# A change to a kernel

A Trainium2 kernel in raw Bass. Each change is traced through the code before it is run; then its result is given, and at the end why.

## The inputs

From the reference program:

~~~python
kernel_name = 'mk_decoder_postln_d1_seqx_r8_305cf8'
~~~

The reference program's inputs, by name, type and shape:

~~~text
x: float32 [2, 512, 128]
ctx_1024: float32 [2, 154, 128]
L0_attn_Wq: float32 [128, 128]
L0_attn_Wk: float32 [128, 128]
L0_attn_Wv: float32 [128, 128]
L0_attn_Wo: float32 [128, 128]
L0_attn_bo: float32 [128]
L0_xattn_Wq: float32 [128, 128]
L0_xattn_bq: float32 [128]
L0_xattn_Wk: float32 [128, 128]
L0_xattn_bk: float32 [128]
L0_xattn_Wv: float32 [128, 128]
L0_xattn_bv: float32 [128]
L0_xattn_Wo: float32 [128, 128]
L0_xattn_bo: float32 [128]
L0_ffn_gate_w: float32 [15, 128]
L0_ffn_fc1_w: float32 [15, 256, 128]
L0_ffn_fc1_b: float32 [15, 256]
L0_ffn_geglu_mult: float32 [15, 128]
L0_ffn_fc2_w: float32 [15, 128, 128]
L0_ffn_fc2_b: float32 [15, 128]
L0_ffn_s_fc1_w: float32 [512, 128]
L0_ffn_s_fc1_b: float32 [512]
L0_ffn_s_geglu_mult: float32 [256]
L0_ffn_s_fc2_w: float32 [128, 256]
L0_ffn_s_fc2_b: float32 [128]
~~~

## The kernel

This version passes the check below. Parts that the changes do not touch are left out, as marked.

~~~python
from contextlib import ExitStack
import concourse.bass as bass
from concourse import mybir
F32 = mybir.dt.float32
F32R = mybir.dt.float32r
BF16 = mybir.dt.bfloat16
ALU = mybir.AluOpType
ACT = mybir.ActivationFunctionType
AX = mybir.AxisListType
P = 128
D = 128
B, N = 2, 512
NT = B * N // P
TPB = N // P
H, DH = 16, 8
NS = 154
C2 = NS - P
QA = N - NS
QB0 = QA - 2 * P
QB = P - QB0
G = 4
E = 15
U = 17
LNEPS = 1e-5
EPS = 1e-6
NEG = -1e10
PAD = -3e38
# ... lines 28 to 38 stand in the diff
        def sb(name, shape, dt=F32):
            return ctx.enter_context(nc.sbuf_tensor(name, shape, dt))
        def sem(name):
            return ctx.enter_context(nc.semaphore(name))
        bank = [ctx.enter_context(nc.psum_tensor(f"bank{i}", [P, 512], F32)) for i in range(8)]
# ... lines 44 to 49 left out
        maskS = sb("maskS", [P, P], BF16)
        maskT = sb("maskT", [P, P], BF16)
# ... lines 52 to 58 stand in the diff
        wqs_sb = sb("wqs_sb", [P, G, P])
        wks_sb = sb("wks_sb", [P, G, P])
        bqk_sb = sb("bqk_sb", [P, 2, G])
        wv_sb = sb("wv_sb", [P, D])
# ... lines 63 to 82 stand in the diff
        mv = sb("mv", [P, NT, 2])
        lnv = sb("lnv", [P, NT])
        rstd = sb("rstd", [P, NT])
        x1 = sb("x1", [P, NT, D])
        x1b = osb[:].rearrange("p i t d -> p (i t) d")
        epsc = sb("epsc", [P, 1])
        vx = sb("vx", [P, B, 2, D])
        va = sb("va", [P, B, 2, H, 32])
# ... lines 91 to 97 left out
        hisk = sb("hisk", [P, G, B * NS], F32R)
        hisq = hisk
# ... lines 100 to 102 left out
        mA = sb("mA", [P, B, H])
        mB = sb("mB", [P, B, H])
        mmA = sb("mmA", [P, G, P])
# ... lines 106 to 114 stand in the diff
        rstd2 = sb("rstd2", [P, NT])
        y2 = x_sb
        x2 = xb
        x2hi = sb("x2hi", [P, B, N], F32R)
        x2lo = sb("x2lo", [P, B, N], F32R)
        ghi = sb("ghi", [P, 16], F32R)
        glo = sb("glo", [P, 16], F32R)
        LG = E + 5
        lg = sb("lg", [P, NT, LG])
        top = sb("top", [P, NT, 8])
        vals = sb("vals", [P, NT, 8])
        rep = sb("rep", [P, NT, LG])
        sel = sb("sel", [P, NT, E])
        dl = sb("dl", [P, NT, E])
        el = sb("el", [P, NT, E])
        em = sb("em", [P, NT, E])
        zs = sb("zs", [P, NT])
        s3 = sb("s3", [P, NT])
        dn = sb("dn", [P, NT])
        rd = sb("rd", [P, NT])
# ... lines 135 to 145 stand in the diff
        a = eq
        yT = qT
        st3 = sb("st3", [P, NT, 6])
# ... lines 149 to 157 stand in the diff
                 "kst_mm kst_full kst_his ks_ready qst_mm qst_full qst_his qs_ready x1T_mm x1T_ready "
                 "s_mm m_ready mhi_ready mlo_ready mt_mm sT_mm p_ready pv_mm oraw_ready db_mm rdx_ready "
# ... lines 160 to 166 stand in the diff
        block = ctx.enter_context(nc.Block())
        PAIRS = [(2, 3), (6, 7), (0, 1), (4, 5)]
        POS = {t: 2 * i + j for i, pr in enumerate(PAIRS) for j, t in enumerate(pr)}
# ... lines 170 to 174 left out
        X2BANK = [1, 7]
        LGBANK = [0, 6]
# ... lines 177 to 194 stand in the diff
                after.setdefault(n, []).append(step)
            return after
# ... lines 197 to 206 stand in the diff
        def slot(k):
            return k // G, k % G
        @block.sync
        def _(sp):
            sp.dma_start(wA_sb[:], wA).then_inc(S["ld_wA"], 16)
            sp.dma_start(ctx_sb[:], ctxT).then_inc(S["ld_ctx"], 16)
            sp.dma_start(wv_sb[:], wv).then_inc(S["ld_wv"], 16)
            sp.dma_start(wks_sb[:], wks).then_inc(S["ld_wks"], 16)
            sp.dma_start(bqk_sb[:, 0, :], bqs).then_inc(S["ld_bias"], 16)
            sp.dma_start(bqk_sb[:, 1, :], bks).then_inc(S["ld_bias"], 16)
            for i, v in enumerate((boA, bv, boX)):
                sp.dma_start(bo_bc[:, i, :], v.partition_broadcast(P)).then_inc(S["ld_bias"], 16)
            sp.dma_start(x_sb[:], x.rearrange("b (k p) d -> p (b k) d", p=P)).then_inc(S["ld_x"], 16)
            sp.dma_start(wqs_sb[:], wqs).then_inc(S["ld_wqs"], 16)
            sp.dma_start(wo_sb[:], wo).then_inc(S["ld_wo"], 16)
            sp.dma_start(wop_sb[:], wop).then_inc(S["ld_wop"], 16)
            sp.dma_start(gate_sb[:, 0:E], gateT).then_inc(S["ld_gate"], 16)
# ... lines 224 to 231 stand in the diff
            for s in range(B):
                if s:
# ... lines 234 to 247 stand in the diff
                sp.dma_start(out.rearrange("b (k p) d -> p (b k) d", p=P)[:, t:t + 2, :],
                             res[:, 2 * i:2 * i + 2, :]).then_inc(S["stored"], 16)
            sp.wait_ge(S["stored"], 64)
        @block.tensor
        def _(pe):
            mm = nc.tensor.matmul
            pe.wait_ge(S["ld_wA"], 16)
            pe.wait_ge(S["ld_xT0"], 16)
            for t in range(NT):
                if t == TPB:
                    pe.wait_ge(S["ld_xT1"], 16)
# ... lines 259 to 262 left out
            for b in range(B):
                mm(bank[4 + b][:], wA_sb[:, 0:D], xT_sb[:, b * N:(b + 1) * N], start=True, stop=True).then_inc(S["q_mm"], 1)
# ... lines 265 to 356 left out
            def scores(n):
                b, c = n // 8, CHUNKS[n % 8]
                bk = bank[sbank(n)]
# ... lines 360 to 389 left out
            def scores_T(n):
                b, c = divmod(n, 8)
                bk = bank[2 + n % 2]
# ... lines 393 to 412 left out
            def pv(b, u):
# ... lines 414 to 418 left out
                for w in range(G):
                    k = G * u + w
                    mm(o[32 * w:32 * w + 32, :], va[:, b, 0, k, :], pT1[:, b, k, :], start=(u % 2 == 0), stop=False,
                       skip_group_check=True, tile_position=(0, 32 * w))
                for w in range(G):
                    k = G * u + w
                    r = mm(o[32 * w:32 * w + 32, P:NS], va[0:C2, b, 1, k, :], pT2[0:C2, b, k, :], start=False, stop=True,
                           skip_group_check=True, tile_position=(0, 32 * w))
# ... lines 427 to 435 left out
            def wo_x(b):
# ... lines 437 to 457 left out
            def router(s):
# ... lines 459 to 470 left out
            def comb_transposes(s):
# ... lines 472 to 498 left out
            for c in range(8):
# ... lines 500 to 502 left out
                if c == XC:
                    comb_transposes(0)
# ... lines 505 to 508 left out
                if c == XJ:
                    wo_x(0)
                if c >= 3 and c % 2:
# ... lines 512 to 536 stand in the diff
            def gated_bias(s):
                pe.wait_ge(S["cT_ready"], s + 1)
                pe.wait_ge(S["ld_small"], 48)
                mm(bank[OUTBANK[s]][:], b2_sb[:], combT[:, s, :], start=False, stop=False, skip_group_check=True)
            def y_transposes(s):
                for k in range(TPB):
                    if k % 2 == 0:
# ... lines 544 to 558 stand in the diff
            pe.wait_ge(S["c_ident16"], 2)
            residual(0)
            gated_bias(0)
# ... lines 562 to 570 stand in the diff
            pool.memset(vsb[:, :, P:P + 1], 1.0).then_inc(S["c_misc"], 1)
            pool.memset(mcol[:], 1.0 / NS).then_inc(S["c_misc"], 1)
            pool.memset(epsc[:], LNEPS).then_inc(S["c_misc"], 1)
            pool.memset(headmask[:], 1.0).then_inc(S["c_headmask"], 1)
            pool.memset(ident[:], 0.0).then_inc(S["c_zero"], 1)
            pool.wait_ge(S["c_headmask"], 1)
            hm = headmask[:].rearrange("p (h d) -> p h d", d=DH)
            pool.affine_select(out=hm, in_=hm, compare_op=ALU.is_ge, fill=0.0, base=0,
                               pattern=[[-DH, H], [0, DH]], channel_multiplier=1).then_inc(S["c_headmask"], 1)
            pool.wait_ge(S["c_headmask"], 2)
            pool.affine_select(out=hm, in_=hm, compare_op=ALU.is_ge, fill=0.0, base=DH - 1,
                               pattern=[[DH, H], [0, DH]], channel_multiplier=-1).then_inc(S["c_headmask"], 1)
            pool.wait_ge(S["c_zero"], 1)
            pool.affine_select(out=ident[:], in_=ident[:], compare_op=ALU.not_equal, fill=1.0, base=0,
                               pattern=[[-1, P]], channel_multiplier=1).then_inc(S["c_ident"], 1)
            pool.memset(mv_t2[:], 0.0).then_inc(S["c_mvt0"], 1)
            pool.wait_ge(S["ld_x"], 16)
# ... lines 588 to 598 left out
            pool.wait_ge(S["c_selD0"], 1)
            sd = selD[:].rearrange("p (w c) -> p w c", c=32)
            pool.affine_select(out=sd, in_=sd, compare_op=ALU.not_equal, fill=1.0, base=-DH,
                               pattern=[[-32, G], [0, 32]], channel_multiplier=1).then_inc(S["c_selD"], 1)
            pool.memset(mmA[:], 0.0).then_inc(S["c_mm0"], 1)
            pool.memset(mmB[:], 0.0).then_inc(S["c_mm0"], 1)
            pool.memset(va[:], 0.0).then_inc(S["c_va0"], 1)
            pool.wait_ge(S["c_va0"], 1)
            pool.memset(va[:, :, :, :, DH:DH + 1], 1.0).then_inc(S["va_ready"], 1)
            pool.wait_ge(S["vx_ready"], 2)
            for b in range(B):
                for c, n in enumerate((P, C2)):
                    pool.tensor_copy(va[0:n, b, c, :, 0:DH].rearrange("p (v g) d -> p v g d", v=G),
                                     vx[0:n, b, c, :].rearrange("p (g v d) -> p v g d", g=G, v=G))                        .then_inc(S["va_ready"], 1)
            for g in range(G):
                pool.wait_ge(S["kst_full"], g + 1)
                pool.wait_ge(S["lomask_ready"], 2)
# ... lines 616 to 626 stand in the diff
                pool.tensor_tensor(y2[:, t, :], x1[:, t, :], cb[:, t // TPB, :], ALU.add).then_inc(S["y2a_ready"], 1)
# ... lines 628 to 659 stand in the diff
            for i in range(4):
                dve.wait_ge(S["ek_done"], i + 1)
# ... lines 662 to 664 left out
                dve.scalar_tensor_tensor(out=ksb[:, 2 * i:2 * i + 2, :],
                                         in0=bank[i][:].rearrange("p (t n) -> p t n", t=2)[:, :, 0:P], scalar=0.0,
                                         in1=ek[:, i, :, :], op0=ALU.max, op1=add_).then_inc(S["k_ready"], 1)
            for b in range(B):
                dve.wait_ge(S["eq_done"], b + 1)
                dve.tensor_scalar(eq[:, b, :], eq[:, b, :], 1.0, None, ALU.min).then_inc(S["eqmin_done"], 1)
                dve.wait_ge(S["eqmin_done"], b + 1)
                dve.scalar_tensor_tensor(out=qT[:, b, :], in0=bank[4 + b][:], scalar=0.0, in1=eq[:, b, :],
                                         op0=ALU.max, op1=add_).then_inc(S["q_ready"], 1)
            dve.wait_ge(S["c_headmask"], 3)
            for b in range(B):
                dve.wait_ge(S["kvs_mm"], b + 1)
# ... lines 677 to 684 left out
            dve.tensor_reduce(lomask[:, 0:1], hw[:, :, 2:4, 0], AX.XY, add_).then_inc(S["lomask_ready"], 1)
            dve.tensor_reduce(lomask[:, 1:2], hw[:, :, 1, 0], AX.X, add_).then_inc(S["lomask_ready"], 1)
# ... lines 687 to 730 left out
            dve.tensor_copy(ident16[:], ident[:]).then_inc(S["c_ident16"], 1)
            dve.tensor_copy(maskS[:], maskf[:, 0, :]).then_inc(S["c_mask16"], 1)
            dve.tensor_copy(maskT[:], maskf[:, 1, :]).then_inc(S["c_mask16"], 1)
# ... lines 734 to 742 left out
            def maxima(n):
                b, c = n // 8, CHUNKS[n % 8]
                bk = bank[sbank(n)]
# ... lines 746 to 749 left out
            def maxima_split(b, part):
                if part:
                    dve.wait_ge(S["mt_mm"], b + 1)
                    for hf in range(2):
                        q = qs[:, 2 * hf:2 * hf + 2, b * NS:(b + 1) * NS]
                        dve.tensor_tensor(q, bank[6 + hf][:, 0:2 * NS].rearrange("p (g n) -> p g n", g=2), q.bitcast(F32), add_)\
                            .then_inc(S["qm_ready"], 1)
                    return
                dve.wait_ge(S["m_ready"], 16 * (b + 1))
                dve.wait_ge(S["c_mm0"], 2)
                if b:
                    dve.wait_ge(S["mt_mm"], 1)
                views = [(t[0:r].rearrange("p g (v c) -> p g v c", v=G), m[0:r, b, :].rearrange("p (v g) -> p g v", v=G))
                         for t, m, r in ((mmA, mA, P), (mmB, mB, QB))]
                for to, m in views:
                    dve.tensor_scalar(to[:, :, :, 3 * DH].bitcast(F32R), m, -1.0, None, mul_).then_inc(S["mhi_ready"], 1)
                for n, (to, m) in enumerate(views):
                    dve.wait_ge(S["mhi_ready"], 2 * b + n + 1)
                    dve.scalar_tensor_tensor(out=to[:, :, :, 3 * DH + 1], in0=m, scalar=-1.0, in1=to[:, :, :, 3 * DH],
                                             op0=mul_, op1=sub_).then_inc(S["mlo_ready"], 1)
            def second_norm(tiles, n0):
                stats(lambda t: y2[:, t, :], st2, mv2, tiles, n0, "st2_done", "mv2_ready")
# ... lines 772 to 789 stand in the diff
                    dve.wait_ge(S["rdx_ready"], 2 * b + hf + 1)
                    dve.tensor_tensor(on[:, b, 2 * hf:2 * hf + 2, QB0:2 * P], oraw[:, b, 2 * hf:2 * hf + 2, :],
                                      rdx[:, b, 2 * hf:2 * hf + 2, :], mul_).then_inc(S["on_ready"], 1)
            def attended(b, apply_=True):
                dve.wait_ge(S["wox_mm"], b + 1)
                dve.wait_ge(S["x1b_ready"], 2 * b + 2)
                t = b * TPB + 2
                dve.tensor_tensor(y2[:, t:t + 2, :], bank[WOXBANK[b]][:, 0:2 * P].rearrange("p (t d) -> p t d", t=2), x1b[:, t:t + 2, :], add_)                    .then_inc(S["y2_ready"], 1)
                dve.wait_ge(S["y2_ready"], b + 1)
                second_norm((t, t + 1), 4 + 2 * b)
                if apply_:
                    second_apply((t, t + 1), 2 + b)
            def x2_split(b):
                dve.wait_ge(S["x2hi_ready"], b + 1)
                dve.tensor_tensor(x2lo[:, b, :], bank[X2BANK[b]][:], x2hi[:, b, :].bitcast(F32), sub_).then_inc(S["x2lo_ready"], 1)
            def gates_logits(b):
                T = slice(b * TPB, (b + 1) * TPB)
                dve.wait_ge(S["lg_mm"], b + 1)
                dve.wait_ge(S["c_lg0"], 2)
                dve.tensor_copy(lg[:, T, 0:E], bank[LGBANK[b]][:, 0:TPB * 16].rearrange("p (t e) -> p t e", e=16)[:, :, 0:E])                    .then_inc(S["lg_ready"], 1)
            def gates(b):
                T = slice(b * TPB, (b + 1) * TPB)
                dve.wait_ge(S["lg_ready"], b + 1)
                for t in range(b * TPB, (b + 1) * TPB):
                    dve.max(top[:, t, :], lg[:, t, 0:E]).then_inc(S["top_ready"], 1)
                dve.wait_ge(S["top_ready"], TPB * (b + 1))
                dve.tensor_copy(vals[:, T, 0:3], top[:, T, 0:3]).then_inc(S["vals_ready"], 1)
                dve.tensor_tensor(dl[:, T, :], lg[:, T, 0:E], top[:, T, 0:1].broadcast_to([P, TPB, E]), sub_).then_inc(S["dl_ready"], 1)
                dve.wait_ge(S["vals_ready"], b + 1)
                for t in range(b * TPB, (b + 1) * TPB):
                    dve.match_replace(rep[:, t, :], vals[:, t, :], lg[:, t, :], PAD).then_inc(S["rep_ready"], 1)
                dve.wait_ge(S["rep_ready"], TPB * (b + 1))
                dve.tensor_tensor(sel[:, T, :], rep[:, T, 0:E], lg[:, T, 0:E], ALU.not_equal).then_inc(S["sel_ready"], 1)
                dve.wait_ge(S["el_ready"], b + 1)
                dve.wait_ge(S["sel_ready"], b + 1)
                dve.tensor_tensor(em[:, T, :], el[:, T, :], sel[:, T, :], mul_).then_inc(S["em_ready"], 1)
                dve.tensor_reduce(zs[:, T], el[:, T, :], AX.X, add_).then_inc(S["zs_ready"], 1)
                dve.wait_ge(S["em_ready"], b + 1)
                dve.tensor_reduce(s3[:, T], em[:, T, :], AX.X, add_).then_inc(S["s3_ready"], 1)
                dve.wait_ge(S["s3_ready"], b + 1)
                dve.wait_ge(S["zs_ready"], b + 1)
                dve.scalar_tensor_tensor(out=dn[:, T], in0=zs[:, T], scalar=1e-20, in1=s3[:, T], op0=mul_, op1=add_)                    .then_inc(S["dn_ready"], 1)
                dve.wait_ge(S["dn_ready"], b + 1)
                dve.reciprocal(rd[:, T], dn[:, T]).then_inc(S["rd_ready"], 1)
                dve.wait_ge(S["rd_ready"], b + 1)
                dve.wait_ge(S["c_comb0"], 1)
                dve.tensor_tensor(comb[:, T, 0:E], em[:, T, :], rd[:, T].unsqueeze(2).broadcast_to([P, TPB, E]), mul_)                    .then_inc(S["comb_ready"], 1)
            for n in range(8):
                maxima(n)
                if n == 4:
# ... lines 840 to 843 left out
                    dve.tensor_tensor(glo[:], gate_sb[:], ghi[:].bitcast(F32), sub_).then_inc(S["g_lo"], 1)
                    dve.tensor_copy(identr[:], ident[:]).then_inc(S["c_ident16"], 1)
# ... lines 846 to 849 left out
            for n in range(9, 16):
                maxima(n)
                if n == XN:
                    dve.wait_ge(S["y2a_ready"], 4)
                    second_norm((0, 1, 4, 5), 0)
                if n == XN + 1:
                    second_apply((0, 1, 4, 5), 1)
            maxima_split(1, 0)
            if XD == 0:
                x2_split(0)
            maxima_split(1, 1)
# ... lines 861 to 873 stand in the diff
            attended(0, apply_=False)
            if XK < 17:
                second_apply((2, 3), 2)
# ... lines 877 to 913 stand in the diff
                src = lambda t: bank[6 + t // TPB][:, (t % TPB) * P:(t % TPB + 1) * P]
                stats(src, st3, mv3, T, 4 * b, "st3_done", "mv3_ready")
            def third_apply(b):
                T = range(b * TPB, (b + 1) * TPB)
# ... lines 918 to 931 stand in the diff
        @block.scalar
        def _(act):
            def A(out, in_, f, **kw):
                return nc.scalar.activation(out, in_, f, **kw)
            for b in range(B):
                act.dma_start(xT_sb[:, b * N:(b + 1) * N], xT[:, b * N:(b + 1) * N]).then_inc(S[f"ld_xT{b}"], 16)
            act.preload_act_table_set("natural_log_exp_and_others")
            for i in range(4):
                o = bank[i][:].rearrange("p (t n) -> p t n", t=2)
                act.wait_ge(S["kv_mm"], i + 1)
                A(ek[:, i, :, :], o[:, :, 0:P], ACT.Exp).then_inc(S["ek_done"], 1)
                A(vsb[:, 2 * i:2 * i + 2, 0:P], o[:, :, P:2 * P], ACT.Copy).then_inc(S["v_ready"], 1)
            for b in range(B):
                act.wait_ge(S["q_mm"], b + 1)
                A(eq[:, b, :], bank[4 + b][:], ACT.Exp).then_inc(S["eq_done"], 1)
            def rsqrt(mv_view, ln_view, rs_view, n, names):
                act.wait_ge(S["c_misc"], 3)
# ... lines 949 to 970 left out
            for b in range(B):
                act.wait_ge(S["x1T_mm"], b + 1)
                A(x1T[:, b, :], bank[4 + b][:, QB0:2 * P], ACT.Copy).then_inc(S["x1T_ready"], 1)
            act.wait_ge(S["mv_ready"], 8)
            rsqrt(var_of(mv, 0), tiles_of(lnv, 0), tiles_of(rstd, 0), 2, ("lnv_done", "rstd_ready"))
            act.wait_ge(S["lomask_ready"], 2)
            for g in range(G):
                act.wait_ge(S["qst_full"], g + 1)
                A(hisq[:, g, :], fullq[:, g, :], ACT.Copy, scale=lomask[:, 0:1]).then_inc(S["qst_his"], 1)
            def probabilities(n):
                b, c = divmod(n, 8)
                bk = bank[2 + n % 2]
                act.wait_ge(S["sT_mm"], n + 1)
                A(pT1[:, b, 2 * c:2 * c + 2, :], bk[:, 0:2 * NS].rearrange("p (h n) -> p h n", h=2), ACT.Exp).then_inc(S["p_ready"], 1)
# ... lines 985 to 990 stand in the diff
                act.wait_ge(S["mv2_ready"], 6 + 2 * b)
                rsqrt(mv2[:, t, 1], lnv2[:, t], rstd2[:, t], 2 + b, ("lnv2_done", "rstd2_ready"))
            def x2_hi(b):
                act.wait_ge(S["x2T_mm"], b + 1)
                A(x2hi[:, b, :], bank[X2BANK[b]][:], ACT.Copy).then_inc(S["x2hi_ready"], 1)
            def gate_exp(b):
                T = slice(b * TPB, (b + 1) * TPB)
                act.wait_ge(S["dl_ready"], b + 1)
                A(el[:, T, :], dl[:, T, :], ACT.Exp).then_inc(S["el_ready"], 1)
            def comb_copy(s):
                act.wait_ge(S["cT_mm"], s + 1)
                A(combT[:, s, :], bank[CBANK[s]][0:16, :], ACT.Copy).then_inc(S["cT_ready"], 1)
            def den_inverse(b):
                for hf in range(2):
# ... lines 1005 to 1007 left out
                    A(rdx[:, b, 2 * hf:2 * hf + 2, :], bank[6 + hf][:, 0:2 * NS].rearrange("p (u n) -> p u n", u=2), ACT.Ln)\
                        .then_inc(S["rln_ready"], 1)
                for hf in range(2):
# ... lines 1011 to 1021 stand in the diff
                    act.wait_ge(S["mv2_ready"], 4)
                    rsqrt(var_of(mv2, 0), tiles_of(lnv2, 0), tiles_of(rstd2, 0), 1, ("lnv2_done", "rstd2_ready"))
                if n == XF:
                    x2_hi(0)
                if n == XG:
                    gate_exp(0)
                if n == XH:
# ... lines 1029 to 1040 stand in the diff
                    den_inverse(0)
                if n == XK:
                    attended_rsqrt(0)
            o_copy(1, 0)
            o_copy(1, 1)
            if XK == 16:
                attended_rsqrt(0)
# ... lines 1048 to 1072 stand in the diff
                act.preload_act_table_set("gelu_and_others")
            def yT_copy():
                act.wait_ge(S["fc2_mm"], U)
                A(yT[:, 0, :], bank[OUTBANK[0]][:], ACT.Copy).then_inc(S["yT0_ready"], 1)
            def third_rsqrt(b):
                t = slice(b * TPB, (b + 1) * TPB)
                act.wait_ge(S["mv3_ready"], 4 * b + 4)
                rsqrt(mv3[:, t, 1], lnv3[:, t], rstd3[:, t], b + 1, ("lnv3_done", "rstd3_ready"))
# ... lines 1081 to 1095 stand in the diff
                A(yT[:, 1, hf], bank[OUTBANK[1]][:, hf], ACT.Copy).then_inc(S["yT1_ready"], 1)
            third_rsqrt(1)
def kernel(**inputs):
# ... lines 1099 to 1101 left out
    I = {k: np.asarray(v) for k, v in inputs.items()}
    c = np.ascontiguousarray
    def stacked(w, last):
# ... lines 1105 to 1141 left out
    comb_dram = nc.dram_tensor("comb_d", (E, B, N), F32, kind="Internal").ap()
    out = nc.dram_tensor("out_d", (B, N, D), F32, kind="ExternalOutput").ap()
    build(nc, comb_dram=comb_dram, out=out, **args)
    r = run(nc, [{n + "_d": v for n, v in arrays.items()}], core_ids=[0])
    return r.results[0]["out_d"]
~~~

## The check

Each version is built for the chip and then run in the instruction-level simulator with its race detector on. The run must end, and the outputs must be finite and agree with the reference within bounds. A version can fail by a data race, a semaphore race, a deadlock, NaN or inf, wrong values, a read of memory that it has not written, or a refusal by the build. The simulator fills memory that was never written with NaN and refuses most reads of bytes that still belong to an earlier tile.

## Change 1, to the kernel above

~~~diff
--- before.py
+++ after.py
@@ -28,11 +28,12 @@
 SCALE = DH ** -0.5
 UPL = 4
 R = 4
-WSPLIT = P
 HK = [0,3,6,1,2,3,6,2,3,6]
 XA, XB, XC, XD, XE, XF, XG, XH, XI, XJ, XK, XL, XM, XN = 6, 11, 6, 1, 0, 6, 11, 14, 1, 7, 16, 6, 5, 11
 LAG = 3
-assert QB == C2 and QB0 + QB == P and U == 1 + UPL * 4
+SHARED = U - E
+WA = 12
+assert QB == C2 and QB0 + QB == P
 def build(nc, x, xT, ctxT, wA, boA, wqs, wks, bqs, bks, wv, bv, wo, wop, boX, gateT, w1T, b1, mult,
           w2T, b2, comb_dram, out):
     with ExitStack() as ctx:
@@ -52,7 +53,9 @@
         lomask = sb("lomask", [P, 2])
         mcol = sb("mcol", [P, 1])
         x_sb = sb("x_sb", [P, NT, D])
-        xT_sb = sb("xT_sb", [P, NT * P])
+        early = sb("early", [P, U * 2 * P + 48])
+        late = sb("late", [P, U * D])
+        xT_sb = early[:, 0:1024]
         wA_sb = sb("wA_sb", [P, 4 * D])
         ctx_sb = sb("ctx_sb", [P, B * NS])
         bo_bc = sb("bo_bc", [P, 3, D])
@@ -63,20 +66,20 @@
         wo_sb = sb("wo_sb", [P, D])
         wop_sb = sb("wop_sb", [P, G, D])
         gate_sb = sb("gate_sb", [P, 16])
-        w1_sb = sb("w1_sb", [P, U, 2 * P])
+        w1_sb = early[:, 0:U * 2 * P].rearrange("p (u n) -> p u n", u=U)
         b1_sb = sb("b1_sb", [P, U, 2])
         mult_sb = sb("mult_sb", [P, U])
-        w2_sb = sb("w2_sb", [P, U, D])
+        w2_sb = late[:].rearrange("p (u n) -> p u n", u=U)
         b2_sb = sb("b2_sb", [16, D])
         ek = sb("ek", [P, 4, 2, P])
-        ksb = sb("ksb", [P, NT, P])
-        vsb = sb("vsb", [P, NT, P + 1])
-        eq = sb("eq", [P, B, N])
-        qT = sb("qT", [P, B, N])
-        bd = sb("bd", [P, B, P + H])
+        ksb = early[:, 1024:2048].rearrange("p (t n) -> p t n", t=NT)
+        vsb = early[:, 2048:3080].rearrange("p (t n) -> p t n", t=NT)
+        eq = late[:, 0:1024].rearrange("p (b n) -> p b n", b=B)
+        qT = late[:, 1024:2048].rearrange("p (b n) -> p b n", b=B)
+        bd = early[:, 4104:4392].rearrange("p (b n) -> p b n", b=B)
         rden = sb("rden", [P, 4, 2, H])
         osb = sb("osb", [P, 4, 2, P])
-        oT = sb("oT", [P, 2, 4, P])
+        oT = early[:, 3080:4104].rearrange("p (h c n) -> p h c n", h=2, c=4)
         xb = sb("xb", [P, NT, D])
         y = sb("y", [P, NT, D])
         st = sb("st", [P, NT, 6])
@@ -106,9 +109,9 @@
         mmB = sb("mmB", [P, G, P])
         pT1 = sb("pT1", [P, B, H, NS])
         pT2 = sb("pT2", [P, B, H, C2])
-        oraw = sb("oraw", [P, B, G, NS])
+        oraw = early[:, 2048:2048 + B * G * NS].rearrange("p (b g n) -> p b g n", b=B, g=G)
         rdx = fullk[:].rearrange("p g (b n) -> p (g b n)", b=B).rearrange("p (b g n) -> p b g n", b=B, g=G)
-        on = sb("on", [P, B, G, 2 * P])
+        on = early[:, 0:2048].rearrange("p (b g n) -> p b g n", b=B, g=G)
         st2 = sb("st2", [P, NT, 6])
         mv2 = sb("mv2", [P, NT, 2])
         lnv2 = sb("lnv2", [P, NT])
@@ -135,11 +138,10 @@
         comb = sb("comb", [P, NT, 16])
         combT = sb("combT", [16, B, N])
         comb_bc = pT1[:].rearrange("p b h n -> p (b h n)")[:, 0:B * UPL * N].rearrange("p (s j n) -> p s j n", s=B, j=UPL)
-        w1hi = sb("w1hi", [P, R, 2 * P], F32R)
-        w1lo = hisk[:].rearrange("p g n -> p (g n)")[:, 0:R * 2 * P].rearrange("p (r n) -> p r n", r=R)
-        w2hi = sb("w2hi", [P, R, D], F32R)
-        w2lo = sb("w2lo", [P, R, D], F32R)
-        b1g = sb("b1g", [P, R])
+        w1hi = sb("w1hi", [P, U, 2 * P], F32R)
+        w1lo = sb("w1lo", [P, U, 2 * P], F32R)
+        w2hi = sb("w2hi", [P, U, D], F32R)
+        w2lo = sb("w2lo", [P, U, D], F32R)
         ahi = stacks[:].rearrange("p a g n -> p (a g n)")[:, 0:R * N].rearrange("p (r n) -> p r n", r=R)
         alo = sb("alo", [P, R, N], F32R)
         gl = ek[:].rearrange("p i t n -> p (i t n)").rearrange("p (s n) -> p s n", s=2)
@@ -149,9 +151,9 @@
         mv3 = sb("mv3", [P, NT, 2])
         lnv3 = sb("lnv3", [P, NT])
         rstd3 = sb("rstd3", [P, NT])
-        res = ksb
-        names = ("ld_xT0 ld_xT1 ld_wA ld_x ld_ctx ld_wks ld_wqs ld_bias ld_wv ld_wo ld_wop ld_gate ld_w1 ld_w2 ld_small "
-                 "b1g_ready c_mm0 c_mvt0 c_on0 c_gate0 c_lg0 c_comb0 c_selD0 lomask_ready y2a_ready yT0_ready yT1_ready c_ident c_ident16 c_headmask qm_ready rln_ready c_selD c_maskf c_mask16 c_misc c_va0 c_zero "
+        res = y
+        names = ("ld_xT0 ld_xT1 ld_wA ld_x ld_ctx ld_wks ld_wqs ld_bias ld_wv ld_wo ld_wop ld_gate ld_w1a ld_w1b ld_w2 ld_small "
+                 "c_mm0 c_mvt0 c_on0 c_gate0 c_lg0 c_comb0 c_selD0 lomask_ready y2a_ready yT0_ready yT1_ready c_ident c_ident16 c_headmask qm_ready rln_ready c_selD c_maskf c_mask16 c_misc c_va0 c_zero "
                  "kv_mm q_mm ek_done ekmin_done k_ready v_ready eq_done eqmin_done q_ready kvs_mm bd_ready bdk_ready "
                  "num_mm den_ready rden_ready o_ready oT_mm oT_ready wo_mm xb_ready y_ready st_done mv_ready lnv_done "
                  "rstd_ready x1_ready x1b_ready vx_mm vx_ready va_ready mean_mm mean_ready mvbc_ready cb_mm cb_ready "
@@ -160,7 +162,7 @@
                  "on_ready wox_mm y2_ready st2_done mv2_ready lnv2_done rstd2_ready x2_ready x2T_mm x2hi_ready x2lo_ready "
                  "g_hi g_lo lg_mm lg_ready top_ready vals_ready rep_ready sel_ready dl_ready el_ready em_ready zs_ready s3_ready dn_ready "
                  "rd_ready comb_ready cT_mm cT_ready comb_stored0 comb_stored1 "
-                 "w1hi_ready w1lo_ready w1glo_ready w2hi_ready w2lo_ready g_mm h_mm gelu_done gc_ready a_ready ahi_ready alo_ready fc2_mm "
+                 "w2m_ready w1hi_ready w1lo_ready w2hi_ready w2lo_ready g_mm h_mm gelu_done gc_ready a_ready ahi_ready alo_ready fc2_mm "
                  "yT_ready yt_mm y3_ready st3_done mv3_ready lnv3_done rstd3_ready res_ready stored").split()
         S = {n: sem(n) for n in names}
         slot_filled = [[sem(f"slot_filled{s}{j}") for j in range(UPL)] for s in range(B)]
@@ -177,18 +179,12 @@
         CBANK = [0, 7]
         WOXBANK = [1, 5]
         OUTBANK = [4, 5]
-        WALK = [(0, 7, False), (7, 15, True), (15, 22, False), (22, 30, True), (30, 2 * U, False)]
-        def walk(engine, item, after={}):
-            for n0, n1, loop in WALK:
-                if not loop:
-                    for n in range(n0, n1):
-                        item(n, n // U, n % U, n)
-                        for step in after.get(n, ()):
-                            step()
-                else:
-                    with engine.Fori(0, (n1 - n0) // UPL) as i:
-                        for j in range(UPL):
-                            item(UPL * i + (n0 + j), n0 // U, UPL * i + (n0 + j - U * (n0 // U)), n0 + j)
+        def after_item(n, after):
+            for step in after.get(n, ()):
+                step()
+        def gated(n):
+            s, u = divmod(n, U)
+            return s * E + u - SHARED + 1
         def hooks(*steps):
             after = {}
             for n, step in steps:
@@ -197,10 +193,6 @@
         def PE_AFTER(wo_x, attended_x2, router, comb_transposes, y_transposes):
             return hooks((HK[0], lambda: wo_x(1)), (HK[1], attended_x2), (HK[2], lambda: router(1)),
                          (15, lambda: comb_transposes(1)), (20, lambda: y_transposes(0)))
-        def back(n, s, u, k):
-            if isinstance(n, int):
-                return n - k, (n - k) // U, (n - k) % U
-            return n - k, s, u - k
         CHUNKS = [0, 2, 4, 6, 1, 3, 5, 7]
         def sbank(n):
             return n % 4 if n < 8 else n % 2
@@ -224,8 +216,13 @@
             sp.dma_start(b1_sb[:], b1).then_inc(S["ld_small"], 16)
             sp.dma_start(mult_sb[:], mult).then_inc(S["ld_small"], 16)
             sp.dma_start(b2_sb[:], b2).then_inc(S["ld_small"], 16)
-            sp.dma_start(w1_sb[:], w1T).then_inc(S["ld_w1"], 16)
+            sp.wait_ge(S["q_mm"], 2)
+            sp.wait_ge(S["kvs_mm"], 2)
+            sp.dma_start(w1_sb[:, 0:WA, :], w1T[:, 0:WA, :]).then_inc(S["ld_w1a"], 16)
+            sp.wait_ge(S["num_mm"], 4)
             sp.dma_start(w2_sb[:], w2T).then_inc(S["ld_w2"], 16)
+            sp.wait_ge(S["wo_mm"], 2)
+            sp.dma_start(w1_sb[:, WA:U, :], w1T[:, WA:U, :]).then_inc(S["ld_w1b"], 16)
             sp.wait_ge(S["cT_ready"], 1)
             sp.dma_start(comb_dram[:, 0, :], combT[0:E, 0, :]).then_inc(S["comb_stored0"], 16)
             sp.wait_ge(S["pv_mm"], 8)
@@ -234,14 +231,11 @@
                     sp.wait_ge(S["cT_ready"], 2)
                     sp.dma_start(comb_dram[:, 1, :], combT[0:E, 1, :]).then_inc(S["comb_stored1"], 16)
                 sp.wait_ge(S[f"comb_stored{s}"], 16)
-                for j in range(1, UPL):
-                    sp.dma_start(comb_bc[:, s, j, :], comb_dram[j - 1, s, :].partition_broadcast(P))\
-                        .then_inc(slot_filled[s][j], 16)
-                with sp.Fori(0, (U - 1) // UPL - 1) as i:
-                    for j in range(UPL):
-                        sp.wait_ge(S["gc_ready"], UPL * i + (j + 2 + U * s))
-                        sp.dma_start(comb_bc[:, s, j, :], comb_dram[bass.ds(UPL * i + (UPL + j - 1), 1), s, :].partition_broadcast(P))\
-                            .then_inc(slot_filled[s][j], 16)
+                for e in range(E):
+                    j = e % UPL
+                    if e >= UPL:
+                        sp.wait_ge(S["gc_ready"], s * E + e - UPL + 1)
+                    sp.dma_start(comb_bc[:, s, j, :], comb_dram[e, s, :].partition_broadcast(P)).then_inc(slot_filled[s][j], 16)
             for i in range(4):
                 sp.wait_ge(S["res_ready"], 2 * (i + 1))
                 t = ORDER2[2 * i]
@@ -512,25 +506,27 @@
                     pv(1, (c - 3) // 2)
             pv(1, 3)
             den_bc(1)
-            def fc1(n, s, r):
-                pe.wait_ge(S["w1hi_ready"], n + 1)
-                pe.wait_ge(S["w1lo_ready"], n + 1)
-                pe.wait_ge(S["w1glo_ready"], n + 1)
+            def fc1(n):
+                s, u = divmod(n, U)
+                if s == 0:
+                    pe.wait_ge(S["w1lo_ready"], u + 1)
                 for part, (c, signal) in enumerate(((slice(P, 2 * P), "g_mm"), (slice(0, P), "h_mm"))):
-                    bk = bank[2 * part + r % 2]
-                    if r >= 2:
+                    bk = bank[2 * part + n % 2]
+                    if n >= 2:
                         pe.wait_ge(S["gelu_done" if part == 0 else "a_ready"], n - 1)
-                    mm(bk[:], w1hi[:, r % R, c], x2hi[:, s, :], start=True, stop=False)
-                    mm(bk[:], w1hi[:, r % R, c], x2lo[:, s, :], start=False, stop=False)
-                    mm(bk[:], w1lo[:, r % R, c], x2hi[:, s, :], start=False, stop=True).then_inc(S[signal], 1)
-            def fc2(n, s, r, last=False):
-                pe.wait_ge(S["w2lo_ready"], n + 1)
+                    mm(bk[:], w1hi[:, u, c], x2hi[:, s, :], start=True, stop=False)
+                    mm(bk[:], w1hi[:, u, c], x2lo[:, s, :], start=False, stop=False)
+                    mm(bk[:], w1lo[:, u, c], x2hi[:, s, :], start=False, stop=True).then_inc(S[signal], 1)
+            def fc2(n):
+                s, u = divmod(n, U)
+                if s == 0:
+                    pe.wait_ge(S["w2lo_ready"], u + 1)
                 pe.wait_ge(S["alo_ready"], n + 1)
                 o = bank[OUTBANK[s]][:]
-                mm(o, w2hi[:, r % R, :], ahi[:, r % R, :], start=False, stop=False, skip_group_check=True)
-                mm(o, w2hi[:, r % R, :], alo[:, r % R, :], start=False, stop=False, skip_group_check=True)
-                i = mm(o, w2lo[:, r % R, :], ahi[:, r % R, :], start=False, stop=last, skip_group_check=True)
-                i.then_inc(S["fc2_mm"], 1)
+                mm(o, w2hi[:, u, :], ahi[:, n % R, :], start=False, stop=False, skip_group_check=True)
+                mm(o, w2hi[:, u, :], alo[:, n % R, :], start=False, stop=False, skip_group_check=True)
+                mm(o, w2lo[:, u, :], ahi[:, n % R, :], start=False, stop=(u == U - 1), skip_group_check=True)\
+                    .then_inc(S["fc2_mm"], 1)
             def residual(s):
                 mm(bank[OUTBANK[s]][:], identr[:], x2hi[:, s, :], start=True, stop=False, skip_group_check=True)
                 mm(bank[OUTBANK[s]][:], identr[:], x2lo[:, s, :], start=False, stop=False, skip_group_check=True)
@@ -544,15 +540,6 @@
                         pe.wait_ge(S[f"yT{s}_ready"], 1 + (s * k) // 2)
                     r = nc.tensor.transpose(bank[6 + s][:, k * P:(k + 1) * P], yT[:, s, k * P:(k + 1) * P], ident[:])
                 r.then_inc(S["yt_mm"], 1)
-            def ffn_item(n, s, u, r):
-                if isinstance(n, int) and n % U == 0 and n:
-                    pe.wait_ge(S["y2_ready"], 2)
-                    residual(1)
-                    gated_bias(1)
-                fc1(n, s, r)
-                if r >= LAG:
-                    m, ms, _ = back(n, s, u, LAG)
-                    fc2(m, ms, r - LAG, last=isinstance(m, int) and m == U - 1)
             def attended_x2():
                 x2_transposes(1, 0)
                 x2_transposes(1, 1)
@@ -562,9 +549,17 @@
             pe.wait_ge(S["cT_ready"], 1)
             pe.wait_ge(S["p_ready"], 32)
             pe.wait_ge(S["y2_ready"], 1)
-            walk(pe, ffn_item, PE_AFTER(wo_x, attended_x2, router, comb_transposes, y_transposes))
-            for m in range(2 * U - LAG, 2 * U):
-                fc2(m, 1, m, last=(m == 2 * U - 1))
+            after = PE_AFTER(wo_x, attended_x2, router, comb_transposes, y_transposes)
+            for n in range(2 * U + LAG):
+                if n == U:
+                    pe.wait_ge(S["y2_ready"], 2)
+                    residual(1)
+                    gated_bias(1)
+                if n < 2 * U:
+                    fc1(n)
+                if n >= LAG:
+                    fc2(n - LAG)
+                after_item(n, after)
             y_transposes(1)
         @block.gpsimd
         def _(pool):
@@ -616,11 +611,23 @@
                 pool.tensor_scalar(hisk[:, g, :], fullk[:, g, :], lomask[:, 1:2], None, ALU.mult).then_inc(S["kst_his"], 1)
                 pool.wait_ge(S["kst_his"], g + 1)
                 pool.tensor_tensor(ks[:, g, :], fullk[:, g, :], hisk[:, g, :].bitcast(F32), ALU.subtract)                    .then_inc(S["ks_ready"], 1)
-            pool.memset(on[:], 0.0).then_inc(S["c_on0"], 1)
             pool.memset(gate_sb[:, E:16], 0.0).then_inc(S["c_gate0"], 1)
             pool.memset(lg[:], PAD).then_inc(S["c_lg0"], 1)
             pool.memset(vals[:], PAD).then_inc(S["c_lg0"], 1)
             pool.memset(comb[:, :, E:16], 1.0).then_inc(S["c_comb0"], 1)
+            def w1lo_stage(u):
+                pool.wait_ge(S["w1hi_ready"], min(u // 4, 3) + 1)
+                pool.tensor_tensor(w1lo[:, u, :], w1_sb[:, u, :], w1hi[:, u, :].bitcast(F32), ALU.subtract).then_inc(S["w1lo_ready"], 1)
+            def w2lo_stage(u):
+                pool.wait_ge(S["w2hi_ready"], min(u // 4, 3) + 1)
+                pool.tensor_tensor(w2lo[:, u, :], w2_sb[:, u, :], w2hi[:, u, :].bitcast(F32), ALU.subtract).then_inc(S["w2lo_ready"], 1)
+            pool.wait_ge(S["ld_w2"], 16)
+            pool.wait_ge(S["ld_small"], 48)
+            for u in range(U):
+                pool.tensor_tensor(w2_sb[:, u, :], w2_sb[:, u, :], mult_sb[:, u:u + 1].broadcast_to([P, D]), ALU.mult)\
+                    .then_inc(S["w2m_ready"], 1)
+            for u in range(6):
+                w1lo_stage(u)
             for t in (0, 1, 4, 5):
                 pool.wait_ge(S["cb_ready"], 1)
                 pool.wait_ge(S["x1_ready"], POS[t] + 1)
@@ -628,32 +635,19 @@
             for n, t in enumerate((2, 3, 6, 7)):
                 pool.wait_ge(S["x1_ready"], POS[t] + 1)
                 pool.tensor_tensor(x1b[:, t, :], x1[:, t, :], bo_bc[:, 2, :], ALU.add).then_inc(S["x1b_ready"], 1)
-            def w1lo_stage(n, u, r):
-                pool.wait_ge(S["w1hi_ready"], n + 1)
-                pool.tensor_tensor(w1lo[:, r % R, 0:WSPLIT], w1_sb[:, bass.ds(u, 1), 0:WSPLIT].rearrange("p a n -> p (a n)"),
-                                   w1hi[:, r % R, 0:WSPLIT].bitcast(F32), ALU.subtract).then_inc(S["w1lo_ready"], 1)
-            pool.wait_ge(S["ld_w1"], 16)
-            for n in range(R):
-                w1lo_stage(n, n, n)
-            pool.wait_ge(S["pv_mm"], 8)
-            for s in range(B):
-                pool.memset(comb_bc[:, s, 0, :], 1.0).then_inc(slot_filled[s][0], 16)
-            def pool_item(n, s, u, r):
-                first = isinstance(n, int) and n % U == 0
-                pool.wait_ge(S["gelu_done"], n + 1)
-                static = isinstance(n, int)
-                off = (r - U * s - 1)
-                j = 0 if first else off % UPL
-                fill = 0 if first else (u - 1) // UPL if static else None
-                if static:
-                    pool.wait_ge(slot_filled[s][j], 16 * (fill + 1))
-                else:
-                    pool.wait_ge(slot_filled[s][j], 4 * u - 4 * (j + 1) + 16)
-                pool.tensor_tensor(gl[:, r % 2, :], gl[:, r % 2, :], comb_bc[:, s, j, :], ALU.mult).then_inc(S["gc_ready"], 1)
-                if r >= 2 and (not static or n + 2 < 2 * U):
-                    m, _, mu = back(n, s, u, -2)
-                    w1lo_stage(m, mu, r + 2)
-            walk(pool, pool_item)
+            for u in range(6, U):
+                w1lo_stage(u)
+            pool.wait_ge(S["w1lo_ready"], U)
+            pool.memset(on[:], 0.0).then_inc(S["c_on0"], 1)
+            for u in range(U):
+                w2lo_stage(u)
+            for n in range(2 * U):
+                s, u = divmod(n, U)
+                if u >= SHARED:
+                    e = u - SHARED
+                    pool.wait_ge(S["gelu_done"], n + 1)
+                    pool.wait_ge(slot_filled[s][e % UPL], 16 * (e // UPL + 1))
+                    pool.tensor_tensor(gl[:, n % 2, :], gl[:, n % 2, :], comb_bc[:, s, e % UPL, :], ALU.mult).then_inc(S["gc_ready"], 1)
         @block.vector
         def _(dve):
             sub_, add_, mul_ = ALU.subtract, ALU.add, ALU.mult
@@ -772,18 +766,6 @@
             def second_apply(tiles, n):
                 dve.wait_ge(S["rstd2_ready"], n)
                 apply(x2, lambda t: y2[:, t, :], mv2, rstd2, tiles, "x2_ready")
-            def w1glo_stage(n, u, r):
-                dve.wait_ge(S["w1hi_ready"], n + 1)
-                dve.tensor_tensor(w1lo[:, r % R, WSPLIT:], w1_sb[:, bass.ds(u, 1), WSPLIT:].rearrange("p a n -> p (a n)"),
-                                  w1hi[:, r % R, WSPLIT:].bitcast(F32), sub_).then_inc(S["w1glo_ready"], 1)
-            def b1g_stage(n, u, r):
-                dve.tensor_copy(b1g[:, r % R:r % R + 1], b1_sb[:, bass.ds(u, 1), 1:2].rearrange("p a b -> p (a b)"))\
-                    .then_inc(S["b1g_ready"], 1)
-            def w2lo_stage(n, u, r):
-                dve.wait_ge(S["w2hi_ready"], n + 1)
-                dve.scalar_tensor_tensor(out=w2lo[:, r % R, :], in0=w2_sb[:, bass.ds(u, 1), :].rearrange("p a n -> p (a n)"),
-                                         scalar=mult_sb[:, bass.ds(u, 1)], in1=w2hi[:, r % R, :].bitcast(F32), op0=mul_, op1=sub_)\
-                    .then_inc(S["w2lo_ready"], 1)
             def o_normalise(b):
                 dve.wait_ge(S["c_on0"], 1)
                 for hf in range(2):
@@ -861,13 +843,6 @@
             if XD == 1:
                 x2_split(0)
             dve.wait_ge(S["ld_small"], 48)
-            dve.wait_ge(S["ld_w1"], 16)
-            dve.wait_ge(S["ld_w2"], 16)
-            b1g_stage(0, 0, 0)
-            b1g_stage(1, 1, 1)
-            for n in range(R):
-                w1glo_stage(n, n, n)
-                w2lo_stage(n, n, n)
             gates_logits(0)
             gates(0)
             o_normalise(0)
@@ -877,37 +852,23 @@
             o_normalise(1)
             if XK == 17:
                 second_apply((2, 3), 2)
-            def act_product(n, u, r):
-                dve.wait_ge(S["gc_ready"], n + 1)
+            def act_product(n):
+                s, u = divmod(n, U)
+                if u >= SHARED:
+                    dve.wait_ge(S["gc_ready"], gated(n))
+                else:
+                    dve.wait_ge(S["gelu_done"], n + 1)
                 dve.wait_ge(S["h_mm"], n + 1)
-                if r >= 2:
+                if n == 0:
+                    dve.wait_ge(S["w2lo_ready"], U)
+                if n >= 2:
                     dve.wait_ge(S["alo_ready"], n - 1)
-                dve.scalar_tensor_tensor(out=a[:, r % 2, :], in0=bank[2 + r % 2][:],
-                                         scalar=b1_sb[:, bass.ds(u, 1), 0:1].rearrange("p a b -> p (a b)"),
-                                         in1=gl[:, r % 2, :], op0=add_, op1=mul_).then_inc(S["a_ready"], 1)
-            def act_lo(n, r):
+                dve.scalar_tensor_tensor(out=a[:, n % 2, :], in0=bank[2 + n % 2][:], scalar=b1_sb[:, u, 0:1],
+                                         in1=gl[:, n % 2, :], op0=add_, op1=mul_).then_inc(S["a_ready"], 1)
+            def act_lo(n):
                 dve.wait_ge(S["ahi_ready"], n + 1)
-                dve.tensor_tensor(alo[:, r % R, :], a[:, r % 2, :], ahi[:, r % R, :].bitcast(F32), sub_)\
+                dve.tensor_tensor(alo[:, n % R, :], a[:, n % 2, :], ahi[:, n % R, :].bitcast(F32), sub_)\
                     .then_inc(S["alo_ready"], 1)
-            def dve_item(n, s, u, r):
-                static = isinstance(n, int)
-                if r >= 1:
-                    m, _, mu = back(n, s, u, 1)
-                    act_product(m, mu, r - 1)
-                if r >= 2:
-                    m, _, mu = back(n, s, u, 2)
-                    act_lo(m, r - 2)
-                if r >= 2:
-                    m, _, mu = back(n, s, u, 2)
-                    if r - 2 >= R:
-                        w2lo_stage(m, mu, r - 2)
-                    if not static or n + 2 < 2 * U:
-                        m, _, mu = back(n, s, u, -2)
-                        w1glo_stage(m, mu, r + 2)
-                        dve.wait_ge(S["gelu_done"], n - 1)
-                if not static or n + 2 < 2 * U:
-                    m, _, mu = back(n, s, u, -2)
-                    b1g_stage(m, mu, r + 2)
             def third_norm(b):
                 dve.wait_ge(S["yt_mm"], b + 1)
                 T = range(b * TPB, (b + 1) * TPB)
@@ -918,14 +879,14 @@
                 src = lambda t: bank[6 + t // TPB][:, (t % TPB) * P:(t % TPB + 1) * P]
                 dve.wait_ge(S["rstd3_ready"], b + 1)
                 apply(res, src, mv3, rstd3, T, "res_ready")
-            walk(dve, dve_item, hooks((HK[3], lambda: attended(1, apply_=False)), (HK[4], lambda: second_apply((6, 7), 3)),
-                                      (HK[5], lambda: x2_split(1)), (HK[6], lambda: (gates_logits(1), gates(1))), (21, lambda: third_norm(0))))
-            n = 2 * U - 1
-            act_lo(n - 1, n - 1)
-            act_product(n, U - 1, n)
-            w2lo_stage(n - 1, U - 2, n - 1)
-            w2lo_stage(n, U - 1, n)
-            act_lo(n, n)
+            after = hooks((HK[3], lambda: attended(1, apply_=False)), (HK[4], lambda: second_apply((6, 7), 3)),
+                          (HK[5], lambda: x2_split(1)), (HK[6], lambda: (gates_logits(1), gates(1))), (21, lambda: third_norm(0)))
+            for n in range(2 * U + 2):
+                if 1 <= n <= 2 * U:
+                    act_product(n - 1)
+                if n >= 2:
+                    act_lo(n - 2)
+                after_item(n, after)
             third_apply(0)
             third_norm(1)
             third_apply(1)
@@ -985,6 +946,7 @@
                 A(pT2[0:C2, b, 2 * c:2 * c + 2, :], bk[0:C2, 2 * NS:2 * NS + 2 * C2].rearrange("p (h n) -> p h n", h=2), ACT.Exp)                    .then_inc(S["p_ready"], 1)
             def o_copy(b, hf):
                 act.wait_ge(S["pv_mm"], 4 * b + 2 * hf + 2)
+                act.wait_ge(S["w1lo_ready"], U)
                 A(oraw[:, b, 2 * hf:2 * hf + 2, :], bank[4 + hf][:, 0:2 * NS].rearrange("p (u n) -> p u n", u=2), ACT.Copy)                    .then_inc(S["oraw_ready"], 1)
             def attended_rsqrt(b):
                 t = slice(b * TPB + 2, b * TPB + 4)
@@ -1011,11 +973,14 @@
                     act.wait_ge(S["rln_ready"], 2 * b + hf + 1)
                     A(rdx[:, b, 2 * hf:2 * hf + 2, :], rdx[:, b, 2 * hf:2 * hf + 2, :], ACT.Exp, scale=-1.0)\
                         .then_inc(S["rdx_ready"], 1)
-            def w1hi_stage(u, r):
-                A(w1hi[:, r % R, :], w1_sb[:, bass.ds(u, 1), :].rearrange("p a n -> p (a n)"), ACT.Copy).then_inc(S["w1hi_ready"], 1)
-            def w2hi_stage(u, r):
-                A(w2hi[:, r % R, :], w2_sb[:, bass.ds(u, 1), :].rearrange("p a n -> p (a n)"), ACT.Copy,
-                  scale=mult_sb[:, bass.ds(u, 1)]).then_inc(S["w2hi_ready"], 1)
+            act.wait_ge(S["ld_w1a"], 16)
+            for k in range(3):
+                A(w1hi[:, 4 * k:4 * k + 4, :], w1_sb[:, 4 * k:4 * k + 4, :], ACT.Copy).then_inc(S["w1hi_ready"], 1)
+            act.wait_ge(S["ld_w1b"], 16)
+            A(w1hi[:, WA:U, :], w1_sb[:, WA:U, :], ACT.Copy).then_inc(S["w1hi_ready"], 1)
+            for k, (u0, u1) in enumerate(((0, 4), (4, 8), (8, WA), (WA, U))):
+                act.wait_ge(S["w2m_ready"], u1)
+                A(w2hi[:, u0:u1, :], w2_sb[:, u0:u1, :], ACT.Copy).then_inc(S["w2hi_ready"], 1)
             for n in range(16):
                 probabilities(n)
                 if n == XI:
@@ -1029,12 +994,6 @@
                     comb_copy(0)
                 if n == 7:
                     o_copy(0, 0)
-                if XM <= n < XM + R:
-                    act.wait_ge(S["ld_w1"], 16)
-                    act.wait_ge(S["ld_w2"], 16)
-                    act.wait_ge(S["ld_small"], 48)
-                    w1hi_stage(n - XM, n - XM)
-                    w2hi_stage(n - XM, n - XM)
                 if n == 9:
                     o_copy(0, 1)
                 if n == 11:
@@ -1048,25 +1007,14 @@
             den_inverse(1)
             if XK == 17:
                 attended_rsqrt(0)
-            def gelu(n, r):
+            def gelu(n):
                 act.wait_ge(S["g_mm"], n + 1)
-                act.wait_ge(S["b1g_ready"], n + 1)
-                A(gl[:, r % 2, :], bank[r % 2][:], ACT.Gelu, bias=b1g[:, r % R:r % R + 1]).then_inc(S["gelu_done"], 1)
-            def act_hi(n, r):
+                A(gl[:, n % 2, :], bank[n % 2][:], ACT.Gelu, bias=b1_sb[:, n % U, 1:2]).then_inc(S["gelu_done"], 1)
+            def act_hi(n):
                 act.wait_ge(S["a_ready"], n + 1)
-                if r >= R:
+                if n >= R:
                     act.wait_ge(S["fc2_mm"], n - R + 1)
-                A(ahi[:, r % R, :], a[:, r % 2, :], ACT.Copy).then_inc(S["ahi_ready"], 1)
-            def act_item(n, s, u, r):
-                if r >= 2:
-                    m, _, mu = back(n, s, u, 2)
-                    act_hi(m, r - 2)
-                    if r - 2 >= R:
-                        w2hi_stage(mu, r - 2)
-                gelu(n, r)
-                if r >= 2 and (not isinstance(n, int) or n + 2 < 2 * U):
-                    _, _, mu = back(n, s, u, -2)
-                    w1hi_stage(mu, r + 2)
+                A(ahi[:, n % R, :], a[:, n % 2, :], ACT.Copy).then_inc(S["ahi_ready"], 1)
             def with_exp_table(step):
                 act.preload_act_table_set("natural_log_exp_and_others")
                 step()
@@ -1081,15 +1029,16 @@
             def comb_copy1():
                 comb_copy(1)
             act.preload_act_table_set("gelu_and_others")
-            walk(act, act_item, hooks((HK[7], lambda: with_exp_table(lambda: attended_rsqrt(1))), (HK[8], lambda: x2_hi(1)),
-                                      (HK[9], lambda: with_exp_table(lambda: gate_exp(1))), (15, comb_copy1),
-                                      (20, yT_copy)))
-            m = 2 * U - 1
-            act_hi(m - 1, m - 1)
-            w2hi_stage(U - 2, m - 1)
-            w2hi_stage(U - 1, m)
-            act.preload_act_table_set("natural_log_exp_and_others")
-            act_hi(m, m)
+            after = hooks((HK[7], lambda: with_exp_table(lambda: attended_rsqrt(1))), (HK[8], lambda: x2_hi(1)),
+                          (HK[9], lambda: with_exp_table(lambda: gate_exp(1))), (15, comb_copy1), (20, yT_copy))
+            for n in range(2 * U + 2):
+                if n >= 2:
+                    act_hi(n - 2)
+                if n < 2 * U:
+                    gelu(n)
+                if n == 2 * U:
+                    act.preload_act_table_set("natural_log_exp_and_others")
+                after_item(n, after)
             third_rsqrt(0)
             act.wait_ge(S["fc2_mm"], 2 * U)
             for hf in (slice(0, 2 * P), slice(2 * P, N)):
~~~

### Trace

1. The hunks in order:
- Constants: `WSPLIT` goes; `SHARED = 2` and `WA = 12` arrive; one assert is loosened.
- Buffers: `early` is [P,4400] fp32 and `late` [P,2176]. `xT_sb`, `w1_sb`, `ksb`, `vsb`, `oT`, `bd`, `oraw`, `on` become views of `early`; `w2_sb`, `eq`, `qT` (hence `a`, `yT`) views of `late`.
- `w1hi/w1lo/w2hi/w2lo` hold all 17 units; `b1g` goes; `res` becomes `y`.
- Semaphores: `ld_w1` splits into `ld_w1a/b`, `w2m_ready` arrives, `b1g_ready` and `w1glo_ready` go.
- `walk`/`back` are replaced by unrolled loops and `gated(n)`.
- SP: weight loads are gated; comb rows fill slots `e % 4`.
- PE: `fc1`, `fc2` and the main loop are rewritten.
- Pool: `w2` scaling, all lo parts, a later `on` memset, and gating only for u >= 2.
- DVE: weight stages go; product and lo loops are rewritten.
- ACT: hi parts are made before probabilities; `o_copy` gains a wait; `gelu` reads `b1_sb` directly.

2. View sizes. `vsb` is 8*129 = 1032 columns, 2048:3080. `oT` is 1024, 3080:4104. `bd` is 2*(128+16) = 288, 4104:4392. `oraw` is 2*4*154 = 1232, 2048:3280. `on` is 2048, 0:2048, disjoint from `oraw`. `w1_sb` is 4352. All lie under 4400. In `late`, `eq` and `qT` fill 0:2048 of 2176. Every rearrange divides exactly.

3. Space. Added: 17600 + 8704 + 2*17408 + 2*8704 = 78528 B. Removed: 4096+17408+8704+4096+4128+4096+4096+1088+4096+4928+8192+4096+2048+2048+16 = 73136 B. Growth is 5392 B per partition. Buffers with printed declarations come to about 185 KB; the hidden ones (`fullk`, `stacks`, masks, identities and others) seem to add about 25 KB. The Trainium skill's SBUF page gives about 208 KiB usable, 212992 B. The estimate falls a few KB under that, but declarations at 44-49, 91-97 and 100-102 are left out. No exact total can be formed, so this remains a risk without a finding.

4. Does the first w1 load overwrite live data? It writes early 0:3072, over `xT`, `ksb` and most of `vsb`. SP has `wait_ge(S["q_mm"], 2)`, and the q matmuls follow the kv matmuls on PE, so `xT` has been read. `wait_ge(S["kvs_mm"], 2)` covers the k and v products for both batches: DVE consumes `kvs_mm` at b+1 for b in 0,1. The ACT and DVE writes precede those matmuls.

5. The w2 load covers `eq` and `qT`. It waits for `num_mm` 4. The numerator matmuls read `qT` and `bd`, while `eq` was read by the producer of `qT`. The increments are in left-out lines; `rden [P,4,2,H]` and `osb [P,4,2,P]` show four groups, agreeing with 4. The second w1 load covers 3072:4352: the `vsb` tail, `oT` and most of `bd`. `wo_mm` 2 follows SP's `num_mm` wait. `oT [P,2,4,P]` shows two halves, agreeing with 2; those increments are also hidden.

6. Do the new loads close a cycle? SP waits only on self-attention matmuls, after its early input loads. ACT reaches `ld_w1a/b` after its printed self-attention work. Pool waits for `ld_w2` and `ld_small`, scales 17 units, and makes w1lo 0..5. ACT writes w1hi groups 1..4 before waiting `w2m_ready` 4, 8, 12, 17. Pool produces all w2m values before it waits for w1hi, so neither side waits on the other in a ring. Pool next waits for `x1_ready` and `cb_ready`; ACT's `rsqrt` for those tiles precedes the stages. No cycle appears.

7. Group indices: `min(u//4,3)+1` is 1 for u=0, 2 for u=7, 3 for u=11 and 4 for u=12 and 16. The groups are 0:4, 4:8, 8:12, 12:17, so each lo stage has its hi part. In-place w2 scaling: ACT reads only after the matching `w2m_ready`; Pool's w2lo follows w2hi and so that scaling too. Its same-engine read has an intervening cross-engine wait.

8. Can `on` or `oraw` overwrite weights still being read? Pool does `pool.wait_ge(S["w1lo_ready"], U)` before `memset(on)`, and DVE waits for `c_on0`. ACT's `o_copy` has `act.wait_ge(S["w1lo_ready"], U)`. Each w1lo follows its w1hi, so both readers are finished. The first `o_copy` is at n=7; Pool needs no later ACT result to reach 17, so the wait ends.

9. `a` covers w2 units 0..7. DVE at n=0 waits for `w2lo_ready` U, which implies the w2hi reads too. `yT` covers units 8..15. ACT's copy waits for `fc2_mm` 17; each s=0 fc2 waited for `w2lo_ready` u+1, up to 17. Ordered.

10. ACT lost its wait on `ld_small`. Is the bias read unordered? ACT waited for `w2m_ready`, incremented by Pool only after `pool.wait_ge(S["ld_small"], 48)`. All three small DMAs need 48, so the chain is sound. DVE retains its own wait; `mult_sb` is read by Pool after the same 48.

11. PE. n=0: fc1 waits for w1lo 1. n=2: bank 0 waits for `gelu_done` 1, bank 2 for `a_ready` 1. n=17 uses u=0, already ordered on PE. n=19: fc2(16) stops group 0, with OUTBANK 4. n=36: fc2(33). Banks 0-3 for gates and values match `n % 2`. Residual and bias for s=1 precede fc1(17), before fc2(17) at n=20.

12. FFN ring. ACT step n does `act_hi(n-2)`, then gelu(n): `a_ready` n-1 proves that gl slot n%2 was read. DVE product(n) waits for `alo_ready` n-1, freeing a slot n%2. `act_hi(n)` waits for `fc2_mm` n-3, freeing both ahi and alo slots n%4. At step 6 PE does fc1(6), fc2(3); ACT does hi(4), gelu(6); DVE product(5), lo(4). fc2(3) needs lo(3), done in DVE step 5. Last: DVE product(33) at n=34, lo(33) at 35; ACT hi(33) at 35. All terminate.

13. Gating. The first unit of each s once used slot 0 filled with ones, and u=1 also took that fill; row 0 began at u=2. SHARED=2 agrees. `gated(2)=1`, `gated(16)=15`, `gated(19)=16`, `gated(33)=30`; Pool increments 15 times per s. Products at u=0,1 wait for `gelu_done`. SP e=4 waits for `gc_ready` 1, meaning slot 0 was read. e=14 uses slot 2 and waits for 11; Pool waits for 16*(14//4+1)=64, the fourth fill. For s=1, `comb_bc[:,1]` is separate, and fills 4 and 14 wait for 16 and 26. A fill cannot overlap another on its semaphore.

14. Hooks fire at the same steps. ACT step 15 supplies `cT_ready` 2 before n=19 needs slots of s=1. `yT_copy` at 20 needs fc2(16) from PE step 19, which precedes PE's transposes at 20. DVE's `third_norm(0)` at 21 follows those. No ring forms.

15. `res = y`: y belongs to the first norm, whose results feed x1 and everything up to `third_apply`; printed lines show no late reader. Operands are legal: Pool touches SBUF only, F32R outputs keep F32R tensors, and the broadcast `[P,1]` is a stride-0 read.

16. Weighing: the riskiest new access is `oraw`/`on` over `w1_sb`, closed by the `w1lo_ready` U waits; `a` over `w2_sb` is closed by `w2lo_ready` U. Remaining doubts are the SBUF total and the hidden counts of `num_mm` and `wo_mm`. No printed line yields a fault, so the forecast is a pass.

Verdict before the run: it passes the check (chance of passing: 80 in 100).

### Result

The version passed the check. It also gave the right result on a Trainium2 chip.

## Why change 1 passed

A near version failed with a data race:

~~~text
RaceCondition: Single-core race (core 0)
WRITE(late) without proper synchronization with prior op READ(late) which is Pool instruction #87, but this WRITE is only synchronized with Pool instructions through #86.
Prior Instruction I-1303 :  PL TensorTensor wait:S[w2hi_ready]>=1 out=[dt.float32r@w2lo_set:[[2176, 128], [1, 128]]] in=[dt.float32@late_set:[[2176, 128], [1, 128]], dt.float32@w2hi_set:[[2176, 128], [1, 128]]] op=AluOpType.subtract  update:S[w2lo_ready]++1
[cut]
~~~

From that version to this one:

~~~diff
--- before.py
+++ after.py
@@ -860,4 +860,6 @@
                     dve.wait_ge(S["gelu_done"], n + 1)
                 dve.wait_ge(S["h_mm"], n + 1)
+                if n == 0:
+                    dve.wait_ge(S["w2lo_ready"], U)
                 if n >= 2:
                     dve.wait_ge(S["alo_ready"], n - 1)
~~~

The tightest reuse is in `late`. `w2_sb` fills it, while `a = eq` is `late[:, 0:1024]`, the bytes of w2 units 0 to 7. The first FFN product writes `a[:, 0, :]`, columns 0:512, which hold units 0 to 3. Pool still reads those in `w2lo_stage`.

Unit 0 is ungated, so `act_product(0)` waits on `gelu_done` and `h_mm`, and neither comes from Pool. DVE's last earlier tie to Pool is `c_on0`, waited for in `o_normalise`. Pool signals it at `pool.memset(on[:], 0.0)`, directly before the w2lo loop. The near version therefore knew Pool only through #86, and #87 was the first w2lo subtraction, waiting for `S[w2hi_ready]>=1` and reading `late`. The message does not print the writing instruction; it is likely the product at n = 0.

The added `dve.wait_ge(S["w2lo_ready"], U)` waits for all 17 reads. Each w2lo follows its w2hi, so ACT's reads of `w2_sb` are finished too. Later products follow on the same queue, and `yT` is written only after `fc2_mm` reaches 17.

The rule, that a write must be ordered after every read of the same bytes, comes from the message. Before the change `w2_sb` and `eq` were separate buffers.

The trace in hindsight. Step 9 decided it: it put `a` over units 0..7 and closed the overlap with `w2lo_ready` U, the wait whose removal raced.

Step 3 is false in "1088": `bd` has 288 columns, so 1152 B. Its "73136 B" should be 73200, and "5392 B" should be 5328.

The pass settles the open doubt about the SBUF total. It also shows that the hidden `num_mm` and `wo_mm` counts can be met, and the race detector found no fault in the orders they give. Steps 4 and 5 rested partly on left-out lines, and step 3 guessed the hidden buffers.

To carry over. When separate buffers become views of one, list for each new overlap the last reader on every engine, and check that the first overwriting instruction waits for all of them. Look hardest at an iteration that skips the engine whose signal orders the others, as the ungated unit 0 does here.
